# A change to a kernel

A Trainium2 kernel in Tile for eight cores. Each change is traced through the code before it is run; then its result is given, and at the end why.

## The inputs

From the reference program:

~~~python
kernel_name = 'mk_hybrid_d1_jaxref_r4_0144c8'
~~~

The reference program's inputs, by name, type and shape, before any split over the cores:

~~~text
L0_attn_a_x: bfloat16 [8, 1024, 256]
L0_attn_a_W_qkv: bfloat16 [768, 256]
L0_attn_a_b_qkv: bfloat16 [768]
L0_attn_a_W_o: bfloat16 [256, 256]
L0_attn_a_b_o: bfloat16 [256]
L0_attn_b_W_qkv: bfloat16 [256, 768]
L0_attn_b_W_out: bfloat16 [256, 256]
L0_attn_b_b_out: bfloat16 [256]
L0_ffn_w_gate: bfloat16 [704, 256]
L0_ffn_w_up: bfloat16 [704, 256]
L0_ffn_w_down: bfloat16 [256, 704]
~~~

## The kernel

This version passes the check below.

~~~python
import heapq
import numpy as np
import ml_dtypes
import concourse.bass as bass
from concourse import mybir
from contextlib import ExitStack
A = mybir.AluOpType
F = mybir.ActivationFunctionType
D = mybir.dt
AX = mybir.AxisListType
BF = ml_dtypes.bfloat16
NT = 8
LAG = 4
FLOOR = 1e-12 * 16384.0
def input_shard_spec():
    return {"L0_attn_a_x": (("core_a", "core_b", "hbm"), None, None)}
def _tables():
    p = np.arange(128)
    parts = {}
    parts["ident"] = np.eye(128)
    g = p % 64 == 0
    ok_prev = (p[:, None] > p[None, :]) | g[:, None] | g[None, :]
    parts["prev"] = ok_prev.astype(float)
    inv = 1.0 / 10000.0 ** (np.arange(8, dtype=np.float32) / np.float32(8))
    ang = np.arange(1024, dtype=np.float32)[None, :] * inv[(p % 16) // 2][:, None].astype(np.float32)
    parts["cos"] = np.cos(ang.astype(np.float64))
    parts["sin"] = np.sin(ang.astype(np.float64))
    hh = p // 16
    parts["hm"] = np.repeat((hh[:, None] == np.arange(8)[None, :]).astype(float)[:, :, None], 2, axis=2).reshape(128, 16)
    m = np.arange(32)
    parts["selq"] = ((p[None, :] == 64 * (m % 2)[:, None])).astype(float)
    gm = (m // 2)[:, None] == np.arange(16)[None, :]
    parts["gm"] = np.repeat(gm.astype(float)[:, :, None], 17, axis=2).reshape(32, 272)
    parts = {k: np.concatenate([a, np.zeros((128 - a.shape[0], a.shape[1]))]) for k, a in parts.items()}
    off, o = {}, 0
    for k, v in parts.items():
        off[k] = (o, v.shape[1])
        o += v.shape[1]
    tab = np.concatenate(list(parts.values()), axis=1).astype(BF)
    f = np.zeros((128, 8), np.float32)
    f[:, 0] = (hh % 2 == 0)
    f[:, 1] = (hh % 2 == 1)
    f[:, 2] = np.where(g, -30000.0, 0.0)
    f[:, 3] = -0.5
    f[:, 4] = 0.5
    return tab, off, f
def kernel(tc, ins, outs):
    nc = tc.nc
    v, g, s, t = nc.vector, nc.gpsimd, nc.scalar, nc.tensor
    bf, f32, f16, u16 = D.bfloat16, D.float32, D.float16, D.uint16
    tabnp, off, fnp = _tables()
    tabd = nc.inline_tensor(tabnp)
    fd = nc.inline_tensor(fnp)
    groups = [list(range(8))]
    with ExitStack() as es:
        cst = es.enter_context(tc.sbuf_pool(name="cst", bufs=1))
        wk = es.enter_context(tc.sbuf_pool(name="wk", bufs=2))
        pp = es.enter_context(tc.sbuf_pool(name="pp", bufs=8))
        psS = es.enter_context(tc.psum_pool(name="psS", bufs=2))
        psO = es.enter_context(tc.psum_pool(name="psO", bufs=1))
        psF = es.enter_context(tc.psum_pool(name="psF", bufs=2))
        psA = es.enter_context(tc.psum_pool(name="psA", bufs=3))
        pid = nc.sync.partition_id()
        tab = cst.tile([128, tabnp.shape[1]], bf, name="tab")
        ftab = cst.tile([128, 8], f32, name="ftab")
        X = cst.tile([128, NT, 256], bf, name="X")
        xv = ins["L0_attn_a_x"][0].rearrange("(i p) d -> p i d", p=128)
        setup = cst.tile([128, 4480], bf, name="setup")
        gqf = setup[:]
        wqkv_a = gqf[:, 0:1536].rearrange("p (a b) -> p a b", b=256)
        wo_a = gqf[:, 1536:2048].rearrange("p (a b) -> p a b", b=256)
        wgu_s = gqf[0:88, 2048:2560].rearrange("p (a b) -> p a b", b=256)
        wdn_s = gqf[0:32, 2560:3264]
        wq = gqf[0:88, 3264:3776].rearrange("p (a b) -> p a b", b=256)
        wd = gqf[0:32, 3776:4480]
        brow = cst.tile([128, 512], bf, name="brow")
        bvc = cst.tile([128, 2], bf, name="bvc")
        boa = cst.tile([1, 256], bf, name="boa")
        bob = cst.tile([128, 256], bf, name="bob")
        ba = cst.tile([128, 256], bf, name="ba")
        e0 = cst.tile([128, 128], bf, name="e0")
        v.memset(brow[:], 0.0)
        v.memset(bob[:], 0.0)
        v.memset(ba[:], 0.0)
        v.memset(e0[:], 0.0)
        v.memset(e0[0:1], 1.0)
        wqkv_b = cst.tile([128, 2, 768], bf, name="wqkv_b")
        wout_b = cst.tile([128, 2, 256], bf, name="wout_b")
        def T(name):
            o, n = off[name]
            return tab[:, o:o + n]
        ident = T("ident")
        nc.sync.dma_start(out=X[:, 0:2], in_=xv[:, 0:2])
        nc.scalar.dma_start(out=tab[:, 0:128], in_=tabd[:, 0:128])
        nc.sync.dma_start(out=wqkv_a[:], in_=ins["L0_attn_a_W_qkv"][:].rearrange("(c p) k -> p c k", p=128))
        nc.scalar.dma_start(out=ftab[:], in_=fd[:, :])
        for k, nm in enumerate(("gate", "up")):
            src = ins["L0_ffn_w_" + nm][:].rearrange("(b j) k -> j b k", j=16)
            for jj in range(2):
                nc.sync.dma_start(out=wgu_s[44 * jj:44 * jj + 44, k, :], in_=src[bass.ds(pid * 2 + jj, 1), :, :])
        src = ins["L0_ffn_w_down"][:].rearrange("(b j) k -> j b k", j=16)
        for jj in range(2):
            nc.sync.dma_start(out=wdn_s[16 * jj:16 * jj + 16, :], in_=src[bass.ds(pid * 2 + jj, 1), :, :])
        nc.scalar.dma_start(out=wo_a[:], in_=ins["L0_attn_a_W_o"][:].rearrange("(c p) k -> p c k", p=128))
        bq = ins["L0_attn_a_b_qkv"]
        nc.scalar.dma_start(out=brow[0:1], in_=bq[0:512].unsqueeze(0))
        nc.scalar.dma_start(out=bvc[:], in_=bq[512:768].rearrange("(c p) -> p c", p=128))
        nc.scalar.dma_start(out=boa[:], in_=ins["L0_attn_a_b_o"][:].unsqueeze(0))
        nc.sync.dma_start(out=X[:, 2:8], in_=xv[:, 2:8])
        nc.scalar.dma_start(out=tab[:, 128:], in_=tabd[:, 128:])
        wb = ins["L0_attn_b_W_qkv"][:].rearrange("(b j) n -> j b n", j=16)
        for c in range(2):
            for j in range(8):
                eng = nc.scalar if j % 2 else nc.sync
                eng.dma_start(out=wqkv_b[16 * j:16 * j + 16, c, :], in_=wb[8 * c + j])
        nc.scalar.dma_start(out=wout_b[:], in_=ins["L0_attn_b_W_out"][:].rearrange("(c p) k -> p c k", p=128))
        nc.scalar.dma_start(out=bob[0:1], in_=ins["L0_attn_b_b_out"][:].unsqueeze(0))
        every = cst.tile([128, NT, 8, 256], bf, name="every")
        WA = cst.tile([128, 8, 544], bf, name="WA")
        wqkvT = cst.tile([128, 2, 768], bf, name="wqkvT")
        woT = cst.tile([128, 2, 256], bf, name="woT")
        def pmA(shape, dt):
            return psA.tile(shape, dt, name="mA", tag="mA")
        pmB = pmA
        def pmF(shape, dt):
            return psF.tile(shape, dt, name="mF", tag="mF")
        def tr_weights(src, nch, dst):
            for c in range(2):
                for b in range(0, nch, 6):
                    n = min(6, nch - b)
                    ps = pmF([128, 1024], bf)
                    for q in range(n):
                        t.transpose(ps[:, 128 * q:128 * q + 128], src[:, b + q, 128 * c:128 * c + 128], ident)
                    nc.any.tensor_copy(dst[:, c, 128 * b:128 * (b + n)], ps[:, :128 * n])
        Va = cst.tile([128, NT, 16, 17], bf, name="Va")
        Vb = cst.tile([128, NT, 16, 17], bf, name="Vb")
        Ka = cst.tile([128, NT, 2, 128], bf, name="Ka")
        QmA = [cst.tile([128, 2, 8, 128], bf, name="QmA%d" % k) for k in range(2)]
        QmB = [cst.tile([128, 2, 8, 128], bf, name="QmB%d" % k) for k in range(2)]
        og = cst.tile([128, 272], bf, name="og")
        QKG = cst.tile([128, 4, NT, 16], bf, name="QKG")
        QKB = cst.tile([128, NT, 4, 128], bf, name="QKB")
        VG = cst.tile([128, 2, 8, 17], bf, name="VG")
        wsw = cst.tile([128, 2, 512], bf, name="wsw")
        def quant(dst, src, nb, P, k6, key, vj, rstd=None):
            am = wk.tile([128, nb], f32, name="am" + key)
            s2 = wk.tile([128, nb], f32, name="s2" + key)
            rs = wk.tile([128, nb], bf, name="rs" + key)
            sb = wk.tile([128, nb], bf, name="sb" + key)
            v16 = wk.tile([128, nb * 16], f16, name="v16" + key)
            v.tensor_reduce(am[:P], src, axis=AX.X, op=A.max, apply_absolute_value=True)
            if rstd is None:
                v.tensor_scalar(s2[:P], am[:P], 16384.0 / 6.0, 1e-12 * 16384.0 / k6, op0=A.mult, op1=A.max)
                g.tensor_scalar(sb[:P], am[:P], k6 * 16384.0 / 6.0, 1e-12 * 16384.0, op0=A.mult, op1=A.max)
            else:
                v.tensor_scalar(s2[:P], am[:P], 16384.0 / 6.0, rstd[1], op0=A.mult, op1=A.max)
                v.tensor_scalar(sb[:P], s2[:P], rstd[0], FLOOR, op0=A.mult, op1=A.mult)
            with nc.allow_low_precision(reason="bf16 block scales"):
                v.reciprocal(rs[:P], s2[:P])
            if vj:
                vv = v16[:P].rearrange("p (j b) -> p j b", b=nb)
                sj, dj = src.rearrange("p b j -> p j b"), dst.rearrange("p b j -> p j b")
                rb, sbb = rs[:P].unsqueeze(1).to_broadcast([P, 16, nb]), sb[:P].unsqueeze(1).to_broadcast([P, 16, nb])
            else:
                vv = v16[:P].rearrange("p (b j) -> p b j", j=16)
                sj, dj = src, dst
                rb, sbb = rs[:P].unsqueeze(2).to_broadcast([P, nb, 16]), sb[:P].unsqueeze(2).to_broadcast([P, nb, 16])
            yield 0.9
            v.tensor_tensor(vv, sj, rb, op=A.mult)
            vb = v16[:P].bitcast(u16)
            v.tensor_scalar(vb, vb, 255.0, None, op0=A.add)
            yield 0.8
            v.tensor_scalar(vb, vb, 0xFE00, None, op0=A.bitwise_and)
            v.tensor_tensor(dj, vv, sbb, op=A.mult)
            yield 0.8
        def run(gen):
            for _ in gen:
                pass
        share = cst.tile([128, 544], bf, name="share")
        def prep_ffn():
            for k in range(2):
                run(quant(wq[:, k].rearrange("p (j b) -> p b j", b=16),
                          wgu_s[:, k].rearrange("p (b j) -> p b j", j=16), 16, 88, 1.0, "x2", False))
            ps = pmF([128, 1024], bf)
            for k in range(2):
                for kc in range(2):
                    q = 2 * k + kc
                    t.transpose(ps[:, 88 * q:88 * q + 88], wq[:, k, 128 * kc:128 * kc + 128], ident[:88, :88])
            nc.any.tensor_copy(share[:, 0:352], ps[:, 0:352])
            run(quant(wd[:].rearrange("p (j b) -> p b j", b=44), wdn_s[:].rearrange("p (b j) -> p b j", j=16), 44, 32, 1.0, "h2", False))
            ps = pmF([128, 1024], bf)
            for kc in range(6):
                P = 128 if kc < 5 else 64
                t.transpose(ps[:P, 32 * kc:32 * kc + 32], wd[:, 128 * kc:128 * kc + P], ident[:32, :32])
            nc.any.tensor_copy(share[:, 352:512], ps[:, 0:160])
            nc.any.tensor_copy(share[0:64, 512:544], ps[0:64, 160:192])
            g.memset(share[64:128, 512:544], 0.0)
        def wgu_rhs(k, c, hf):
            o = 176 * k + 88 * c
            return WA[:, 4 * hf:4 * hf + 4, o:o + 88]
        def wdn_rhs(kc, P, natural):
            w = WA[:P, :, 352 + 32 * kc:352 + 32 * kc + 32]
            if natural:
                return w.rearrange("p r (two b) -> p b r two", b=16)
            return w
        def perm(ap):
            return ap.rearrange("p (b j) -> p j b", j=16)
        def ln_stats(x, key):
            st = wk.tile([128, 6], f32, name="st" + key)
            mv = wk.tile([128, 2], f32, name="mv" + key)
            rr = wk.tile([128, 2], f32, name="rr" + key)
            v.bn_stats(st[:], x)
            v.bn_aggr(mv[:], st[:])
            n = 2 if key[0] == "f" else 1
            v.tensor_scalar(mv[:, 1:2], mv[:, 1:2], 1e-5, None, op0=A.add)
            g.tensor_tensor(rr[:, 0:n], mv[:, 1:2].to_broadcast([128, n]), ftab[:, 3:3 + n], op=A.pow)
            return mv, rr
        def transpose2(src, key, pm):
            ps = pm([128, 1024], bf)
            for c in range(2):
                t.transpose(ps[:, 128 * c:128 * c + 128], src[:, 128 * c:128 * c + 128], ident)
            xT = wk.tile([128, 2, 128], bf, name="xT" + key)
            nc.any.tensor_copy(xT[:].rearrange("p a b -> p (a b)"), ps[:, 0:256])
            return xT
        pend = []
        def pop():
            pend.pop(0)()
        def attn_block(j, Qm, Kt, Vt, O, mask, first, last):
            for r in range(4):
                c, hh = r // 2, 4 * (r % 2)
                S = psS.tile([128, 4, 128], f32, name="S")
                t.matmul(S[:], Kt(j, c), Qm[:, c, hh:hh + 4, :], start=True, stop=True)
                P = pp.tile([128, 4, 128], bf, name="P")
                s.activation(P[:].rearrange("p a b -> p (a b)"), S[:].rearrange("p a b -> p (a b)"), F.Exp, scale=0.25)
                if mask == "diag":
                    g.affine_select(out=P[:], in_=P[:], pattern=[[0, 4], [1, 128]], base=0, channel_multiplier=-1,
                                    compare_op=A.is_ge, fill=0.0)
                elif mask == "prev":
                    PREV.tensor_tensor(P[:], P[:], T("prev").unsqueeze(1).to_broadcast([128, 4, 128]), op=A.mult)
                def mm2(P=P, r=r):
                    for q in range(4):
                        h = 4 * r + q
                        t.matmul(O[:, h, :], P[:, q, :], Vt[:, j, h, :], start=(first and h == 0), stop=last, skip_group_check=True)
                yield 0.5
                pend.append(mm2)
                while len(pend) > 4:
                    pop()
        def diag_q(Qm, Q):
            for h in range(8):
                nc.sync.dma_start(out=Qm[16 * h:16 * h + 16, :, h, :], in_=Q[16 * h:16 * h + 16])
        PREV = g
        def norm(O, key):
            rc = wk.tile([128, 16], f32, name="rc" + key)
            v.reciprocal(rc[:], O[:, :, 16])
            on = wk.tile([128, 16, 16], bf, name="on" + key, bufs=3)
            v.tensor_tensor(on[:], O[:, :, 0:16], rc[:].unsqueeze(2).to_broadcast([128, 16, 16]), op=A.mult)
            return on
        def finish_attn(on, wT, bias, xres, dst, key, pm):
            yield 0.8
            oT = transpose2(on[:].rearrange("p a b -> p (a b)"), "o" + key, pm)
            yield 0.8
            ps = pm([128, 512], f32)
            o = ps[:, 0:256]
            t.matmul(o, e0[:], perm(bias[:]), start=True, stop=False)
            t.matmul(o, ident, xres, start=False, stop=False)
            for c in range(2):
                t.matmul(o, oT[:, c], perm(wT[:, c, :]), start=False, stop=(c == 1))
            nc.any.tensor_copy(dst[:], o)
            yield 0.8
        def A_prep(i):
            xn = wk.tile([128, 256], bf, name="xna")
            mv, rr = ln_stats(X[:, i, :], "a")
            v.tensor_scalar(xn[:], X[:, i, :], mv[:, 0:1], rr[:, 0:1], op0=A.subtract, op1=A.mult)
            xT = transpose2(xn[:], "a", pmA)
            Q = wk.tile([128, 2, 128], bf, name="Qa")
            ps = pmA([128, 512], f32)
            for m in range(4):
                o = ps[:, 128 * m:128 * m + 128]
                if m < 2:
                    t.matmul(o, brow[:, 128 * m:128 * m + 128], e0[:], start=True, stop=False)
                for c in range(2):
                    t.matmul(o, wqkvT[:, c, 128 * m:128 * m + 128], xT[:, c], start=(m >= 2 and c == 0), stop=(c == 1))
            nc.any.tensor_copy(Q[:].rearrange("p a b -> p (a b)"), ps[:, 0:256])
            diag_q(QmA[i % 2], Q)
            Q2 = QmA[i % 2]
            nc.any.tensor_copy(Ka[:, i].rearrange("p a b -> p (a b)"), ps[:, 256:512])
            ps = pmA([128, 512], f32)
            for c in range(2):
                t.matmul(ps[:, 0:256], xT[:, c], wqkvT[:, c, 512:768], start=(c == 0), stop=(c == 1))
            nc.any.tensor_copy(Va[:, i, :, 0:16], ps[:, 0:256].rearrange("p (h d) -> p h d", d=16))
            Q2a[i] = Q2
        Q2a = {}
        def A_job(i, done):
            O = psO.tile([128, 16, 17], f32, name="O")
            for k, j in enumerate([i] + list(range(i))):
                yield from attn_block(j, Q2a[i], lambda j, c: Ka[:, j, c, :], Va, O, "diag" if j == i else None, k == 0, k == i)
                if k == 0 and i + 1 < NT:
                    A_prep(i + 1)
            pend.append(lambda: done(norm(O, "a")))
        def F_stage(x1, dst, last, key):
            mv, rr = ln_stats(x1[:], "f" + key)
            xc = wk.tile([128, 256], bf, name="xc" + key)
            v.tensor_scalar(xc[:], x1[:], mv[:, 0:1], 1.0 / FLOOR, op0=A.subtract, op1=A.mult)
            yield 1.2
            xq = wk.tile([128, 256], bf, name="xq" + key)
            yield from quant(xq[:].rearrange("p (j b) -> p b j", b=16), xc[:].rearrange("p (j b) -> p b j", b=16), 16, 128,
                             1.0, "x" + key, True, rstd=(rr[:, 0:1], rr[:, 1:2]))
            xT = transpose2(xq[:], "f" + key, pmF)
            yield 0.8
            h = wk.tile([128, 704], bf, name="h" + key)
            for hf in range(2):
                pg = pmF([128, 512], f32)
                pu = pmF([128, 512], f32)
                for k, ps in ((0, pg), (1, pu)):
                    for c in range(2):
                        t.matmul(ps[:, 0:352], xT[:, c], wgu_rhs(k, c, hf), start=(c == 0), stop=(c == 1))
                th = wk.tile([128, 352], bf, name="th" + key)
                s.activation(th[:], pg[:, 0:352], F.Tanh, scale=0.5)
                a = wk.tile([128, 352], f32, name="aa")
                v.scalar_tensor_tensor(a[:], th[:], 1.0, pg[:, 0:352], op0=A.add, op1=A.mult)
                v.tensor_tensor(h[:, 352 * hf:352 * hf + 352], a[:], pu[:, 0:352], op=A.mult)
                yield 1.8
            hq = wk.tile([128, 768], bf, name="hq" + key)
            g.memset(hq[:, 704:768], 0.0)
            yield from quant(hq[:, 0:704].rearrange("p (j b) -> p b j", b=44), h[:].rearrange("p (j b) -> p b j", b=44), 44, 128, 0.5, "h" + key, True)
            ps = pmF([128, 1024], bf)
            for kc in range(6):
                t.transpose(ps[:, 128 * kc:128 * kc + 128], hq[:, 128 * kc:128 * kc + 128], ident)
            hT = wk.tile([128, 6, 128], bf, name="hT" + key)
            nc.any.tensor_copy(hT[:].rearrange("p a b -> p (a b)"), ps[:, 0:768])
            yield 1.2
            ps = pmF([128, 512], f32)
            o = ps[:, 0:256]
            t.matmul(o, ident, x1[:].rearrange("p (j b) -> p b j", b=16) if last else x1[:], start=True, stop=False)
            for kc in range(6):
                t.matmul(o, hT[:, kc], wdn_rhs(kc, 128, last), start=False, stop=(kc == 5))
            nc.any.tensor_copy(dst[:], o)
            yield 1.4
        def B_prep(i, x2):
            xn = wk.tile([128, 256], bf, name="xnb")
            mv, rr = ln_stats(x2[:], "b")
            v.tensor_scalar(xn[:], x2[:], mv[:, 0:1], rr[:, 0:1], op0=A.subtract, op1=A.mult)
            yield 1.8
            xT = transpose2(xn[:], "b", pmB)
            yield 0.8
            m1 = wk.tile([128, 4, 128], bf, name="m1")
            m2 = wk.tile([128, 4, 128], bf, name="m2")
            for w, md, tb in ((wqkv_b, m1, "cos"), (wsw, m2, "sin")):
                ps = pmB([128, 512], f32)
                for m in range(4):
                    for c in range(2):
                        t.matmul(ps[:, 128 * m:128 * m + 128], w[:, c, 128 * m:128 * m + 128], xT[:, c], start=(c == 0), stop=(c == 1))
                v.tensor_tensor(md[:], ps[:].rearrange("p (a b) -> p a b", b=128),
                                T(tb)[:, 128 * i:128 * i + 128].unsqueeze(1).to_broadcast([128, 4, 128]), op=A.mult)
                yield 0.8
            QK = QKB[:, i]
            v.tensor_tensor(QK, m1[:], m2[:], op=A.add)
            while i >= 2 and i - 2 not in bdone:
                yield 0.5
            Q2 = QmB[i % 2]
            diag_q(Q2, QK[:, 0:2])
            Q2b[i] = Q2
            gl = QK.rearrange("p m (a b) -> p m a b", b=64)[:, :, :, 0]
            hm = T("hm").rearrange("p (h two) -> p h two", two=2)
            for m in range(4):
                g.tensor_tensor(QKG[:, m, i, :].rearrange("p (h two) -> p h two", two=2),
                                gl[:, m].unsqueeze(1).to_broadcast([128, 8, 2]), hm, op=A.mult)
            ps = pmB([128, 512], f32)
            for c in range(2):
                t.matmul(ps[:, 0:256], xT[:, c], wqkv_b[:, c, 512:768], start=(c == 0), stop=(c == 1))
            nc.any.tensor_copy(Vb[:, i, :, 0:16], ps[:, 0:256].rearrange("p (h d) -> p h d", d=16))
            yield 1.5
        Q2b = {}
        def B_job(i, done):
            O = psO.tile([128, 16, 17], f32, name="O")
            if i >= 2:
                tt = i - 2
                for h in range(8):
                    nc.sync.dma_start(out=VG[16 * tt + 2 * h:16 * tt + 2 * h + 2, :, h, :],
                                      in_=Vb[0:128:64, tt].rearrange("p (c h) d -> p c h d", c=2)[:, :, h, :])
            Q = QKB[:, i, 0:2]
            kb = lambda j, c: QKB[:, j, 2 + c, :]
            if i >= 1:
                yield from attn_block(i - 1, Q2b[i], kb, Vb, O, "prev", True, False)
            yield from attn_block(i, Q2b[i], kb, Vb, O, "diag", i == 0, i < 2)
            if i >= 2:
                n = i - 1
                ps = pmB([128, 512], f32)
                for c in range(2):
                    t.matmul(ps[:, 128 * c:128 * c + 128], QKG[:, 2 + c].rearrange("p a b -> p (a b)"), Q[:, c], start=True, stop=True)
                Pg = wk.tile([128, 2, 128], bf, name="Pg")
                s.activation(Pg[:].rearrange("p a b -> p (a b)"), ps[:, 0:256], F.Exp, scale=0.25)
                yield 0.5
                ps = pmB([128, 512], f32)
                for j in range(n):
                    for c in range(2):
                        t.matmul(ps[:, 32 * j + 16 * c:32 * j + 16 * c + 16], QKB[:, j, 2 + c], QKG[:, c, i, :], start=True, stop=True)
                Pq = wk.tile([128, 6, 32], bf, name="Pq")
                s.activation(Pq[:, 0:n].rearrange("p a b -> p (a b)"), ps[:, 0:32 * n], F.Exp, scale=0.25, bias=ftab[:, 2:3])
                yield 0.5
                while pend:
                    pop()
                for c in range(2):
                    t.matmul(O[:, 8 * c:8 * c + 8, :].rearrange("p a b -> p (a b)"), Pg[:, c],
                             VG[:, c].rearrange("p a b -> p (a b)"), start=False, stop=False, skip_group_check=True)
                ps = pmB([128, 512], f32)
                for j in range(n):
                    t.matmul(ps[0:32, 0:272], Pq[:, j], Vb[:, j].rearrange("p a b -> p (a b)"), start=(j == 0), stop=(j == n - 1))
                v.tensor_tensor(og[0:32], ps[0:32, 0:272], T("gm")[0:32], op=A.mult)
                def last():
                    t.matmul(O[:].rearrange("p a b -> p (a b)"), T("selq"), og[:], start=False, stop=True, skip_group_check=True)
                    done(norm(O, "b"))
                pend.append(last)
            else:
                pend.append(lambda: done(norm(O, "b")))
        g.memset(Va[:, :, :, 16:17], 1.0)
        for q in QmA:
            v.memset(q[:], 0.0)
        tr_weights(wqkv_a, 6, wqkvT)
        tr_weights(wo_a, 2, woT)
        ps = pmF([128, 512], f32)
        for c in range(2):
            t.matmul(ps[0:1, 0:256], bvc[:, c:c + 1], woT[:, c, :], start=(c == 0), stop=(c == 1))
        v.tensor_tensor(ba[0:1], ps[0:1, 0:256], boa[:], op=A.add)
        def setup_b():
            g.memset(Vb[:, :, :, 16:17], 1.0)
            g.memset(QKG[:], 0.0)
            g.memset(og[:], 0.0)
            for q in QmB:
                g.memset(q[:], 0.0)
            g.memset(VG[:], 0.0)
            for c in range(2):
                we = wqkv_b[:, c, 0:512].rearrange("p (a two) -> p a two", two=2)
                se = wsw[:, c].rearrange("p (a two) -> p a two", two=2)
                g.tensor_scalar(se[:, :, 0], we[:, :, 1], -1.0, 0.0, op0=A.mult, op1=A.add)
                g.tensor_scalar(se[:, :, 1], we[:, :, 0], 1.0, 0.0, op0=A.mult, op1=A.add)
        with tc.collective(replica_groups=groups, shared_outs=[every[:], WA[:]], sems=NT + 1) as cc:
            A_prep(0)
            heap = []
            seq = [0]
            def spawn(at, gen):
                heapq.heappush(heap, (at, seq[0], gen))
                seq[0] += 1
            now = [0.0]
            ready = set()
            bdone = {}
            def ffn_weights():
                yield 0.0
                prep_ffn()
                cc.remote_dma_broadcast_einops(WA[:], share[:], remote_sem=cc.sems[NT], repeat="R p f -> S p R f")
                cc.wait_inc(cc.sems[NT], 16, acquire=[WA[:]])
                yield 4.0
                setup_b()
            def attn_lane():
                a, b = 0, 0
                while a < NT or b < NT:
                    if a < NT and not (b in ready and a - b >= LAG):
                        i = a
                        a += 1
                        yield from A_job(i, lambda on, i=i: spawn(now[0] + 0.5, chain(i, on)))
                    elif b in ready:
                        i = b
                        b += 1
                        yield from B_job(i, lambda on, i=i: bdone.__setitem__(i, on))
                    else:
                        while pend:
                            pop()
                        yield 0.5
                while pend:
                    pop()
            def chain(i, on):
                x1 = wk.tile([128, 256], bf, name="x1", bufs=4)
                yield from finish_attn(on, woT, ba, perm(X[:, i, :]), x1, "a", pmA)
                x2 = wk.tile([128, 256], bf, name="x2", bufs=6)
                yield from F_stage(x1, x2, False, "1")
                yield from B_prep(i, x2)
                ready.add(i)
                while i not in bdone:
                    yield 0.5
                x3 = wk.tile([128, 256], bf, name="x3", bufs=4)
                yield from finish_attn(bdone[i], wout_b, bob, x2[:], x3, "b", pmB)
                x4 = wk.tile([128, 256], bf, name="x4", bufs=3)
                yield from F_stage(x3, x4, True, "2")
                cc.remote_dma_broadcast_einops(every[:, i], x4[:], remote_sem=cc.sems[i], repeat="R p f -> S p R f")
                cc.wait_inc(cc.sems[i], 16, acquire=[every[:, i]])
                nc.sync.dma_start(out=outs[0][:, 128 * i:128 * i + 128, :].rearrange("r p f -> p r f"), in_=every[:, i])
            spawn(0.0, attn_lane())
            spawn(3.0, ffn_weights())
            while heap:
                now[0], _, gen = heapq.heappop(heap)
                try:
                    dt = next(gen)
                except StopIteration:
                    continue
                spawn(now[0] + dt, gen)
~~~

## The check

Each version is built for the chip and then run in the instruction-level simulator with its race detector on. The run must end, and the outputs must be finite and agree with the reference within bounds. A version can fail by a data race, a semaphore race, a deadlock, NaN or inf, wrong values, a read of memory that it has not written, or a refusal by the build. The simulator fills memory that was never written with NaN and refuses most reads of bytes that still belong to an earlier tile. Tile gives a tile its slot at its first write; tiles of one tag take their slots in the order in which the code first writes them, while other ready work may be reordered; a deadlock over slots is found when the kernel is built.

## Change 1, to the kernel above

~~~diff
--- before.py
+++ after.py
@@ -10,7 +10,7 @@
 AX = mybir.AxisListType
 BF = ml_dtypes.bfloat16
 NT = 8
-LAG = 4
+LAG = 5
 FLOOR = 1e-12 * 16384.0
 def input_shard_spec():
     return {"L0_attn_a_x": (("core_a", "core_b", "hbm"), None, None)}
@@ -20,7 +20,7 @@
     parts["ident"] = np.eye(128)
     g = p % 64 == 0
     ok_prev = (p[:, None] > p[None, :]) | g[:, None] | g[None, :]
-    parts["prev"] = ok_prev.astype(float)
+    parts["prev"] = np.where(ok_prev, 0.0, -30000.0)
     inv = 1.0 / 10000.0 ** (np.arange(8, dtype=np.float32) / np.float32(8))
     ang = np.arange(1024, dtype=np.float32)[None, :] * inv[(p % 16) // 2][:, None].astype(np.float32)
     parts["cos"] = np.cos(ang.astype(np.float64))
@@ -229,14 +229,14 @@
             for r in range(4):
                 c, hh = r // 2, 4 * (r % 2)
                 S = psS.tile([128, 4, 128], f32, name="S")
-                t.matmul(S[:], Kt(j, c), Qm[:, c, hh:hh + 4, :], start=True, stop=True)
+                if mask == "prev":
+                    t.matmul(S[:], ident, T("prev").unsqueeze(1).to_broadcast([128, 4, 128]), start=True, stop=False)
+                t.matmul(S[:], Kt(j, c), Qm[:, c, hh:hh + 4, :], start=(mask != "prev"), stop=True)
                 P = pp.tile([128, 4, 128], bf, name="P")
                 s.activation(P[:].rearrange("p a b -> p (a b)"), S[:].rearrange("p a b -> p (a b)"), F.Exp, scale=0.25)
                 if mask == "diag":
                     g.affine_select(out=P[:], in_=P[:], pattern=[[0, 4], [1, 128]], base=0, channel_multiplier=-1,
                                     compare_op=A.is_ge, fill=0.0)
-                elif mask == "prev":
-                    PREV.tensor_tensor(P[:], P[:], T("prev").unsqueeze(1).to_broadcast([128, 4, 128]), op=A.mult)
                 def mm2(P=P, r=r):
                     for q in range(4):
                         h = 4 * r + q
@@ -245,10 +245,9 @@
                 pend.append(mm2)
                 while len(pend) > 4:
                     pop()
-        def diag_q(Qm, Q):
+        def diag_q(Qm, Q, both=False):
             for h in range(8):
-                nc.sync.dma_start(out=Qm[16 * h:16 * h + 16, :, h, :], in_=Q[16 * h:16 * h + 16])
-        PREV = g
+                (nc.scalar if both and h % 2 else nc.sync).dma_start(out=Qm[16 * h:16 * h + 16, :, h, :], in_=Q[16 * h:16 * h + 16])
         def norm(O, key):
             rc = wk.tile([128, 16], f32, name="rc" + key)
             v.reciprocal(rc[:], O[:, :, 16])
@@ -281,7 +280,7 @@
                 for c in range(2):
                     t.matmul(o, wqkvT[:, c, 128 * m:128 * m + 128], xT[:, c], start=(m >= 2 and c == 0), stop=(c == 1))
             nc.any.tensor_copy(Q[:].rearrange("p a b -> p (a b)"), ps[:, 0:256])
-            diag_q(QmA[i % 2], Q)
+            diag_q(QmA[i % 2], Q, i == 0)
             Q2 = QmA[i % 2]
             nc.any.tensor_copy(Ka[:, i].rearrange("p a b -> p (a b)"), ps[:, 256:512])
             ps = pmA([128, 512], f32)
@@ -355,11 +354,6 @@
                 yield 0.8
             QK = QKB[:, i]
             v.tensor_tensor(QK, m1[:], m2[:], op=A.add)
-            while i >= 2 and i - 2 not in bdone:
-                yield 0.5
-            Q2 = QmB[i % 2]
-            diag_q(Q2, QK[:, 0:2])
-            Q2b[i] = Q2
             gl = QK.rearrange("p m (a b) -> p m a b", b=64)[:, :, :, 0]
             hm = T("hm").rearrange("p (h two) -> p h two", two=2)
             for m in range(4):
@@ -369,6 +363,11 @@
             for c in range(2):
                 t.matmul(ps[:, 0:256], xT[:, c], wqkv_b[:, c, 512:768], start=(c == 0), stop=(c == 1))
             nc.any.tensor_copy(Vb[:, i, :, 0:16], ps[:, 0:256].rearrange("p (h d) -> p h d", d=16))
+            while i >= 2 and i - 2 not in bdone:
+                yield 0.5
+            Q2 = QmB[i % 2]
+            diag_q(Q2, QK[:, 0:2], i >= 5)
+            Q2b[i] = Q2
             yield 1.5
         Q2b = {}
         def B_job(i, done):
@@ -415,7 +414,7 @@
                 pend.append(lambda: done(norm(O, "b")))
         g.memset(Va[:, :, :, 16:17], 1.0)
         for q in QmA:
-            v.memset(q[:], 0.0)
+            v.memset(q[:].rearrange("p a b c -> p (a b c)").bitcast(f32), 0.0)
         tr_weights(wqkv_a, 6, wqkvT)
         tr_weights(wo_a, 2, woT)
         ps = pmF([128, 512], f32)
@@ -423,17 +422,17 @@
             t.matmul(ps[0:1, 0:256], bvc[:, c:c + 1], woT[:, c, :], start=(c == 0), stop=(c == 1))
         v.tensor_tensor(ba[0:1], ps[0:1, 0:256], boa[:], op=A.add)
         def setup_b():
-            g.memset(Vb[:, :, :, 16:17], 1.0)
-            g.memset(QKG[:], 0.0)
-            g.memset(og[:], 0.0)
+            nc.any.memset(Vb[:, :, :, 16:17], 1.0)
+            nc.any.memset(QKG[:], 0.0)
+            nc.any.memset(og[:], 0.0)
+            nc.any.memset(VG[:], 0.0)
             for q in QmB:
-                g.memset(q[:], 0.0)
-            g.memset(VG[:], 0.0)
+                nc.any.memset(q[:].rearrange("p a b c -> p (a b c)").bitcast(f32), 0.0)
             for c in range(2):
                 we = wqkv_b[:, c, 0:512].rearrange("p (a two) -> p a two", two=2)
                 se = wsw[:, c].rearrange("p (a two) -> p a two", two=2)
-                g.tensor_scalar(se[:, :, 0], we[:, :, 1], -1.0, 0.0, op0=A.mult, op1=A.add)
-                g.tensor_scalar(se[:, :, 1], we[:, :, 0], 1.0, 0.0, op0=A.mult, op1=A.add)
+                s.activation(se[:, :, 0], we[:, :, 1], F.Copy, scale=-1.0)
+                s.activation(se[:, :, 1], we[:, :, 0], F.Copy)
         with tc.collective(replica_groups=groups, shared_outs=[every[:], WA[:]], sems=NT + 1) as cc:
             A_prep(0)
             heap = []
~~~

### Trace

1. The diff, hunk by hunk.
 - `LAG` goes 4 to 5: the trace order of A and B jobs, hence the overlap of tags `x1`..`x4` and `on`.
 - `parts["prev"]` becomes 0 / -30000 in the bf16 table.
 - `attn_block`: a `prev` block gets an identity matmul into `S` before K·Q, and the GpSimd multiply of `P` goes.
 - `diag_q`: odd heads may go on `nc.scalar`; `PREV` is removed.
 - `A_prep` passes `i == 0`.
 - `B_prep`: the `bdone` wait and `diag_q` move behind the QKG and Vb writes; `both` is `i >= 5`.
 - The `QmA` memset runs through an f32 view.
 - `setup_b`: memsets on `nc.any`, `QmB` through f32; `wsw` by two ScalarE Copies.

2. LAG: can a tag run out of slots in a cycle? The heap times can be run by hand. `A_job(i)` yields 4(i+1) times 0.5: A0 0-2, A1 2-6, A2 6-12, A3 12-20, A4 20-30. A job's `done` pops about five appends later, so chain 0 starts near t=5, chain 1 near 9, then 15, 23, 33. A chain needs 2.4 (finish) + 13.2 (F_stage) + 5.7 (B_prep) = 21.3, so `ready` has 0 near 26.3.

3. At t=30, a=5, b=0: 5 >= 5 and 0 is ready, so B0 runs 30-32. Then a-b=4, so A5 runs 32-44, B1 44-48, A6 48-62, B2 62-67, A7 67-83, then B3..B7 with a=8. The lane cannot starve: once a is 8, it runs B or drains `pend` and yields.

4. Slots under this order. `x2` is first written 14.2 after the chain starts: chains 0..7 near 19, 23, 29, 37, 47, 61, 79, 100. Its last read is in `finish_attn(bdone[i], ...)`: x2(0) near 36, x2(1) near 52. With bufs=6, x2(6) at 79 needs x2(0) and x2(7) at 100 needs x2(1); both releases stand earlier in the code order. `x1` (4): x1(4) is written near 35, x1(0) last read near 19. `x3` (4): B3..B7 end about 5 apart, x3(7) near 117, x3(3) last read near 106. The two-buffer F_stage tags live at most about 4.5 units (`h`: 3.6 plus 0.9), with stages 5 apart, so at most two overlap. No cycle appears.

5. Does the moved wait create a circular wait? `B_prep(5)` waits for `bdone[3]`. B3 runs 83-88 and its `last` pops about 90; it needs only ready[3], which comes after `bdone[1]` near 50. `B_prep(6)` needs `bdone[4]` (about 95), `B_prep(7)` `bdone[5]` (about 100). Each wait is on i-2, and B jobs run in index order; the base cases 0 and 1 skip the wait. While parked, `B_prep` now holds no `xTb`, `m1` or PSUM tile, because the V matmul and its copy are traced already. Closed by `while i >= 2 and i - 2 not in bdone`.

6. Is `QmB[i % 2]` still overwritten only after its old readers? `bdone[i-2]` is set from `done(norm(O, "b"))`, the last entry of the FIFO `pend`; all S matmuls of B_job(i-2) are traced earlier. So the DMAs follow as write-after-read, which Tile semaphores. `Q2b[i]` is set before `B_prep` ends, hence before `ready.add(i)`. Closed.

7. QKG and Vb slot i are now written before B_job(i-2) may be traced. Does an earlier B job see future keys? `QKG[:, 2 + c]` in B_job(2) covers all eight slots, so slot 4 may hold real keys. `Pg` has non-zero rows 64..79 with or without those keys (an empty slot's score 0 gives Exp 1), but the product is with `VG`, whose rows 16*tt.. are filled only for tt <= i-2 and are otherwise zero from the memset, the ones column too. Contribution: exp(finite)*0 = 0, numerator and denominator. An overflow to inf would spoil it, but these scores come from layer-normalised inputs times the weights, scaled by 0.25, the same kind as the used ones. The `Pq` path reads `QKG[:, c, i]`, its own slot, and `Vb[:, j]` with j < n = i-1. Tile orders the writes against the reads either way. Closed.

8. The additive mask. `ident` as stationary gives out[m,q,n] = prev[m,n]; the removed multiply used P[p,q,n]*prev[p,n], so the orientation agrees, keys on partitions. -30000 rounds to -29952 in bf16; times 0.25 gives about -7490, and Exp gives 0. Allowed entries add exactly 0.0. A fully masked query column would give 0 in the denominator, but `g[:, None]` keeps keys 0 and 64, and the diag block adds its own keys.

9. PSUM for the pair. `S` is 4*128*4 = 2048 bytes, one bank. The identity matmul has start=True and writes all of it; K·Q has start=False and adds. The Trainium skill states that first_mm clears the bits and that later matmuls accumulate where set, and that matmuls complete in program order. For other masks `start=(mask != "prev")` is True. The moving operand has 512 columns at bf16, with a zero step in the middle free dimension; partition dim 0 is untouched. Closed.

10. Who writes `T("prev")`, and when? Columns 128.. of `tab` come by `tab[:, 128:]` on the scalar queue, traced before any use. `ident` is columns 0..127, loaded earlier. Both are tracked tile reads on PE.

11. `diag_q` on `nc.scalar`. The Trainium skill gives ACT as an HWDGE issuer, so plain copies are legal. The eight writes cover disjoint (partition, h) blocks, so mutual order is immaterial; each S matmul reads after the writes of its own four heads by Tile's dependencies. Could an ACT-issued DMA block the Exp it depends on? For i >= 5 it needs QK and the PE reads of B_job(i-2), whose Exps are traced earlier; nothing later in ACT's order is required. For i=0 it needs the `Q` copy, traced just above. No cycle.

12. Memsets through f32. 2*8*128 = 2048 contiguous bf16 become 1024 f32 words of zero, the same bytes. The flattened view is contiguous, and tiles are padded to aligned slots. `nc.any` targets are all SBUF. `setup_b` runs near t=7, `B_prep(0)` near 20, so QKG, QmB, VG, og and Vb's ones precede their first readers in code order.

13. `wsw` by Copy: se[even] = -we[odd], se[odd] = we[even], as before; negation and copy of bf16 are exact. Input and output are SBUF, step 2 in the free dimension, legal on ScalarE. `wqkv_b` is written by DMAs traced earlier. `wsw` is read first in `B_prep(0)`.

14. Removed `PREV`: its only use is deleted with it. `P` in a prev block is now written by the activation alone, and `mm2` reads it after.

15. Weighing. Nothing found fails. The riskiest new access is the early write of QKG slot i while older B jobs read all slots; it closes on `g`'s replacement `nc.any.memset(VG[:], 0.0)` and the per-tt fill of VG. The next risk, slots under LAG 5, closes on the timetable in steps 3 and 4, though those times are approximate. The forecast is a pass.

Verdict before the run: it passes the check (chance of passing: 88 in 100).

### Result

The version passed the check.

## Why change 1 passed

A near version deadlocked:

~~~text
concourse.bass_interp.DeadlockException: Deadlock detected!
Tile hq2_3795 (needed by I-3796, InstMemset from kernel.py::324) is waiting for a slot of tag 'hq2' (without tag= or offset=, a tile's tag is its name) of pool 'wk' (bufs=2); all of that tag's slots are held by hq2_3336, hq2_3544.
Tile x2_2476 (needed by I-2795, BassInstAnyTensorCopy from kernel.py::337) is waiting for a slot of tag 'x2' (without tag= or offset=, a tile's tag is its name) of pool 'wk' (bufs=6); all of that tag's slots are held by x2_1281, x2_1691, x2_2092, x2_523, x2_680, x2_916.
[cut]
~~~

From that version to this one (the hunks that bear on the fault; 8 others are left out):

~~~diff
--- before.py
+++ after.py
@@ -11,5 +11,5 @@
 BF = ml_dtypes.bfloat16
 NT = 8
-LAG = 9
+LAG = 5
 FLOOR = 1e-12 * 16384.0
 def input_shard_spec():
~~~

The place most easily broken is tag `x2` (`bufs=6`), with eight chains holding an `x2` from the end of the first F_stage until `finish_attn(bdone[i], wout_b, bob, x2[:], ...)`. The rule, settled for the builder, is that a slot is taken at the first write, in code order per tag.

`LAG = 5` with `a - b >= LAG` lets B0 run at t=30, B1 at 44 and B2 at 62. In code order `x2` of chain 0 is last read near 36 and that of chain 1 near 52, while chains 6 and 7 first write theirs near 79 and 100.

The near version has `LAG = 9`. Since `a` never exceeds 8 and `b` is at least 0, `a - b >= 9` is never true, so all eight A jobs come first and B0 starts at 72. Chain 6 writes its `x2` near 73, but chain 0's is last read near 78. The message shows it: `x2_2476` waits and six earlier `x2` tiles hold every slot.

Chain 6's `B_prep` also takes `mA` tiles before chain 0's `finish_attn` does, which likely closes the cycle; the message does not name that edge. The `hq2` wait is likely downstream. LAG 9 alone, with the other hunks kept, was not run.

On a chip. No chip run of this version is shown, and a pass in the simulator leaves that open.

The trace in hindsight. The forecast was right. Steps 3 and 4 decided it: the hand timetable for LAG 5, with chains 6 and 7 writing `x2` long after chains 0 and 1 released theirs.

Step 2, "about five appends later": `done` is popped on the fourth later append; chain 0 still starts at 4.5.

Step 4, "B3..B7 end about 5 apart": B7 waits for ready[7] near 107 and ends near 112, nine after B6 at 103, so x3(7) comes near 114, not 117; x3(3) is last read near 104.5, not 106. Step 4, "with stages 5 apart": chains 0 and 1 start 4 apart (4.5 and 8.5), and chains 5 and 6 enter their second F_stage 3 apart (near 102.7 and 105.7), because the lane, waiting for ready[7], drains `pend` at 103; two `h` slots still suffice.

The pass settles, in the simulator, the doubts about the early QKG writes, the additive mask and the memset views.

To carry over. When a schedule constant such as `LAG` changes, list in code order the first write and last read of each multi-slot tile that lives across the two jobs, and check that fewer than `bufs` earlier tiles of the tag still hold slots at the next first write. Check also whether the condition using the constant can still become true.
